# A change to a kernel

A Trainium2 kernel in raw Bass. Each change is traced through the code before it is run; then its result is given, and at the end why.

## The inputs

From the reference program:

~~~python
kernel_name = 'mk_metaformer_d1_conv_nhwc256_r2_303303'
~~~

The reference program's inputs, by name, type and shape:

~~~text
x: float32 [1, 64, 128, 128]
L0_conv_ln_w: float32 [64, 128, 128]
L0_conv_ln_b: float32 [64, 128, 128]
L0_conv_wq: float32 [128, 64]
L0_conv_wk: float32 [128, 64]
L0_conv_wv: float32 [128, 64]
L0_conv_wb: float32 [4, 64]
L0_conv_wg_w: float32 [128, 64]
L0_conv_wg_b: float32 [128]
L0_conv_wrep_w: float32 [64, 128]
L0_conv_wrep_b: float32 [64]
L0_ffn_Wg: float32 [128, 8]
L0_ffn_bg: float32 [8]
L0_ffn_W1: float32 [8, 128, 512]
L0_ffn_b1: float32 [8, 512]
L0_ffn_W2: float32 [8, 512, 128]
L0_ffn_b2: float32 [8, 128]
~~~

## The kernel

This version passes the check below. Parts that the changes do not touch are left out, as marked.

~~~python
from contextlib import ExitStack
import concourse.bass as bass
from concourse import mybir
P = 128
F32 = mybir.dt.float32
F32R = mybir.dt.float32r
F16 = mybir.dt.float16
I32 = mybir.dt.int32
ALU = mybir.AluOpType
ACT = mybir.ActivationFunctionType
AX_X = mybir.AxisListType.X
RSQRT_SEED = float(0x5F3759DF)
BIG = 3.0e38
class Chain:
    def __init__(self, engine, sem):
        self.engine, self.sem, self.count = engine, sem, 0
    def link(self, instruction):
        self.count += 1
        instruction.then_inc(self.sem, 1)
        self.engine.wait_ge(self.sem, self.count)
def wait(engine, sem, value):
    if isinstance(value, int) and value <= 0:
        return
    engine.wait_ge(sem, value)
def rsqrt(nc, chain, y, v, a, b):
    seed_bits = a.bitcast(I32)
    chain.link(nc.vector.tensor_scalar(seed_bits, v.bitcast(I32), 1, None, ALU.arith_shift_right))
    chain.link(nc.vector.tensor_scalar(y.bitcast(I32), seed_bits, -1.0, RSQRT_SEED, ALU.mult, ALU.add))
    for _ in range(3):
        chain.link(nc.vector.tensor_tensor(a, y, y, ALU.mult))
        chain.link(nc.vector.scalar_tensor_tensor(b, a, -0.5, v, ALU.mult, ALU.mult))
        chain.link(nc.vector.scalar_tensor_tensor(y, b, 1.5, y, ALU.add, ALU.mult))
def build(nc, x, ln_w, ln_b, wq, wk, wv, wb, wg_w, wg_b, wrep_w, wrep_b, Wg, bg, W1, b1, W2, b2, out):
    _, C, H, W = x.shape
    NH = wb.shape[0]
    HC = wq.shape[0]
    D = HC // NH
    HALF = H // 2
    R = 4
    UNITS = H // R
    NQ = R * W
    ROWSTATS = 6
    CH = 4
    CR = HALF // CH
    E, _, HID = W1.shape
    HB = HID // P
    TOKENS = C * H
    TILE = 256
    TILES = 2 * TOKENS // TILE + E - 1
    SLOTS = TILES * TILE
    ROW = W + 4
    NOWHERE = 1 << 20
    WPIECE = E * HID // UNITS
    assert W == P and H == P and 2 * C == P and HC == P and UNITS % 2 == 0
    with ExitStack() as ctx:
        def sb(name, shape, dt=F32):
            return ctx.enter_context(nc.sbuf_tensor(name, shape, dt))
        def psum(name, shape=(P, 512), dt=F32):
            return ctx.enter_context(nc.psum_tensor(name, list(shape), dt))
        def sem(name):
            return ctx.enter_context(nc.semaphore(name))
        xt = sb("xt", [P, HALF, W])
        lnw_sb = sb("lnw_sb", [P, 2, CR, W])
        lnb_sb = sb("lnb_sb", [P, 2, CR, W])
        identity = sb("identity", [P, P])
# ... lines 66 to 84 left out
        logit_scale = sb("logit_scale", [P, 1])
        bias_scale = sb("bias_scale", [P, 1])
        brep = sb("brep", [P, 1])
# ... lines 88 to 99 left out
        before = sb("before", [P, P])
# ... lines 101 to 117 left out
        def sba(name, shape, dt=F32):
            return attention_memory.enter_context(nc.sbuf_tensor(name, shape, dt))
        x1 = sba("x1", [P, HALF, W])
# ... lines 121 to 124 left out
        w4l = sba("w4l", [P, 2, 4, P], F32R)
# ... lines 126 to 128 left out
        wrep_h = sba("wrep_h", [P, P], F32R)
        wrep_l = sba("wrep_l", [P, P], F32R)
# ... lines 131 to 134 left out
        biasN = sba("biasN", [P, NH, P])
        xf = sba("xf", [P, NQ])
        xs = [sba(f"xs{p}", [P, NQ], F32R) for p in range(2)]
        qk = [[[sba(f"{n}{part}{p}", [P, NQ], F16) for p in range(2)] for part in "hl"] for n in "qk"]
        L = [sba(f"L{p}", [P, NH, R, P]) for p in range(2)]
        lmin = [sba(f"lmin{p}", [P, NH * R]) for p in range(2)]
# ... lines 141 to 144 left out
        gt = [sba(f"gt{p}", [P, R, HC]) for p in range(2)]
        turn = [sba(f"turn{k}", [P, 1]) for k in range(2)]
        rden = sba("rden", [P, 2, NH])
        on = sba("on", [P, 2, HC])
        og = [sba(f"og{p}", [P, R, HC]) for p in range(2)]
        ogT_h = sba("ogT_h", [P, NQ], F32R)
        ogT_l = sba("ogT_l", [P, NQ], F32R)
        attention_memory.close()
        def sbm(name, shape, dt=F32):
            return ctx.enter_context(nc.sbuf_tensor(name, shape, dt))
# ... lines 155 to 184 left out
        routed = nc.dram_tensor("routed", [SLOTS, ROW], F32, kind="Internal").ap()
        expert_out = nc.dram_tensor("expert_out", [2 * TOKENS + TILES, W], F32, kind="Internal").ap()
        S = [psum(f"S{h}") for h in range(NH)]
        PT = [psum(f"PT{i}") for i in range(2)]
        A = psum("A")
        B = psum("B")
        AB = [A, B]
# ... lines 192 to 214 left out
        xf_ready = sem("xf_ready")
        xs_high = sem("xs_high")
        xs_ready = sem("xs_ready")
        a_full = sem("a_full")
        a_high = sem("a_high")
        a_free = sem("a_free")
        tanh_done = sem("tanh_done")
        s_full = sem("s_full")
        logits_ready = sem("logits_ready")
        exp_done = sem("exp_done")
        pt_full = sem("pt_full")
        ph_ready = sem("ph_ready")
        pl_ready = sem("pl_ready")
        pv_done = sem("pv_done")
        b_free = sem("b_free")
        rden_ready = sem("rden_ready")
        on_ready = sem("on_ready")
        og_ready = sem("og_ready")
        ogt_full = sem("ogt_full")
        ogt_high = sem("ogt_high")
        oproj_done = sem("oproj_done")
# ... lines 236 to 284 left out
        NWDMA = 17
        def chunk(c):
            return slice(c * CR, (c + 1) * CR)
        block = ctx.enter_context(nc.Block())
        def attention_steps(engine, step):
            step(0, 0)
            step(1, 1)
            with engine.Fori(1, UNITS // 2) as g:
                step(2 * g, 0)
                step(2 * g + 1, 1)
            step(UNITS, 0)
            step(UNITS + 1, 1)
        def stages(s):
            if not isinstance(s, int):
                return True, True, True
            return s < UNITS, 1 <= s <= UNITS, s >= 2
        def rows(u, p):
            if isinstance(u, int):
                return slice((u // 2) * R, (u // 2) * R + R)
            g0 = (u - p) * (R // 2)
            return bass.ds(g0, R)
        def tile_steps(engine, step):
            assert TILES % 4 == 3
            step(-1, 1)
# ... lines 309 to 318 left out
        def tile_stages(s):
            if not isinstance(s, int):
                return True, True, True, True
            return s + 1 < TILES, 0 <= s < TILES, 1 <= s <= TILES, s >= 2
        def tile_at(t):
            return slice(t, t + 1) if isinstance(t, int) else bass.ds(t, 1)
        def expert_of(engine, t):
            at = slice(t, t + 1) if isinstance(t, int) else bass.ds(t, 1)
            return engine.value_load(tile_expert_i[0:1, at], min_val=0, max_val=E - 1)
        def pair_steps(engine, step):
            step(0, 0)
            step(1, 1)
            with engine.Fori(1, HALF // R // 2) as g:
                step(2 * g, 0)
                step(2 * g + 1, 1)
# ... lines 334 to 347 left out
        def power_of_two(chain, scale, square, bits, bits2):
            chain.link(nc.vector.tensor_scalar(bits, square.bitcast(I32), 23, None, ALU.arith_shift_right))
            chain.link(nc.vector.tensor_scalar(bits2, bits, -125.0, None, ALU.add))
            chain.link(nc.vector.tensor_scalar(bits, bits2, 1, None, ALU.arith_shift_right))
            chain.link(nc.vector.tensor_scalar(bits2, bits, -1.0, 141.0, ALU.mult, ALU.add))
            chain.link(nc.vector.tensor_scalar(scale.bitcast(I32), bits2, 23, None, ALU.arith_shift_left))
# ... lines 354 to 381 left out
            def load_rows(t, p):
                wait(sp, meta_kept, t - 1)
                sp.dma_start(rows_in[p][:], routed_v[t]).then_inc(rows_loaded[p], 16)
# ... lines 385 to 406 left out
        def _(pool):
# ... lines 408 to 412 left out
            for f in range(2):
                pool.dma_start(wb_sb[f * C:(f + 1) * C, f * NH:(f + 1) * NH], wb.rearrange("h c -> c h"),
                               allow_slow_non_contiguous=True).then_inc(wb_in, 16)
            chain.link(nc.gpsimd.memset(ones[:], 1.0))
            chain.link(nc.gpsimd.memset(bg_f[:], 0.0))
# ... lines 418 to 431 left out
            chain.link(nc.gpsimd.memset(blank[:], 0.0))
            nc.gpsimd.memset(blank[:, W + 1:W + 2], float(NOWHERE)).then_inc(const_ready, 1)
            def split_x1(s, p):
                one, _, _ = stages(s)
                if not one:
                    return
                if p == 0:
                    wait(pool, xs_ready, s)
                    nc.gpsimd.tensor_copy(xf[:].rearrange("p (r w) -> p r w", w=W), x1[:, rows(s, 0), :]).then_inc(xf_ready, 1)
                hi = slice(p * C, (p + 1) * C)
                lo = slice((1 - p) * C, (2 - p) * C)
                pool.wait_ge(xs_high, s + 1)
                nc.gpsimd.tensor_tensor(xs[p][lo], xf[hi], xs[p][hi], ALU.subtract).then_inc(xs_ready, 1)
            pool.wait_ge(x1_ready, CH)
            attention_steps(pool, split_x1)
            pool.wait_ge(hscale_ready, 1)
            for n in range(2):
                raw = w_raw[n][:].rearrange("p a r w -> p (a r w)")
                high, low = (t[:].rearrange("p e b d -> p (e b d)") for t in (w_h[n], w_l[n]))
                nc.gpsimd.tensor_scalar(raw, raw, hscale[:, n:n + 1], None, ALU.mult).then_inc(w_scaled, 1)
                pool.wait_ge(w_scaled, 2 * n + 1)
                nc.gpsimd.tensor_copy(high, raw).then_inc(w_scaled, 1)
                pool.wait_ge(w_scaled, 2 * n + 2)
                nc.gpsimd.tensor_tensor(low, raw, high, ALU.subtract).then_inc(w_split, 1)
            pool.wait_ge(blanked, 16)
            for k in range(2):
                pool.wait_ge(meta_ready, k + 1)
                for i in range(HALF):
                    pool.indirect_dma_start(routed, bass.IndirectOffsetOnAxis(ap=pos[k][:, i:i + 1], axis=0),
                                            pay[:, i, :], None).then_inc(scattered[k], 16)
            def send_rows(s, q, _=None):
                if isinstance(s, int) and s < 2:
                    return
                t, p = s - 2, q
                pool.wait_ge(yidx_ready, t + 1)
                pool.wait_ge(y_ready, t + 1)
                last_place = 2 * TOKENS - 1 + t
                for k in range(2):
                    pool.indirect_dma_start(
                        expert_out, bass.IndirectOffsetOnAxis(ap=yidx[p][:, k:k + 1], axis=0),
                        yo[p][:, k, :], None, bounds_check=last_place, oob_is_err=False).then_inc(y_sent[p], 16)
            tile_steps(pool, send_rows)
        @block.scalar
        def _(act):
# ... lines 476 to 485 left out
            nc.scalar.activation(wrep_ordered[:].rearrange("o (h c) -> o h c", h=NH),
                                 wrep_raw[:].rearrange("o (c h) -> o h c", h=NH), ACT.Copy).then_inc(wrep_reordered, 1)
            for n in range(3):
                chain.link(nc.scalar.activation(square_junk[:, 0:C], wraw[:, n, 0, :], ACT.Square,
# ... lines 490 to 503 left out
            def high_qk(u, p, n):
                act.wait_ge(a_full, 4 * u + n + 1)
                nc.scalar.activation(qk[n][0][p][:], A[:], ACT.Copy).then_inc(a_high, 1)
            def gate_and_high_v(u, p, half):
                act.wait_ge(a_full, 4 * u + 3 + half)
                if half == 0:
                    wait(act, og_ready, 2 * (u - 1))
                    wait(act, pv_done, 4 * (u - 1))
                av = A[:].rearrange("p (r s c) -> p r s c", r=2, s=2)
                nc.scalar.activation(gt[p][:, 2 * half:2 * half + 2, :], av[:, :, 1, :], ACT.Tanh,
                                     scale=0.5).then_inc(tanh_done, 1)
                for r in range(2):
                    last = nc.scalar.activation(vh[p][:, 2 * half + r, :, 0:D],
                                                av[:, r, 0, :].rearrange("p (h d) -> p h d", d=D), ACT.Copy)
                last.then_inc(a_high, 1)
            def high_p(u, i):
                n = 4 * u + i
                act.wait_ge(pt_full, n + 1)
                wait(act, pv_done, n - 1)
                nc.scalar.activation(ph[i % 2][:], PT[i % 2][:], ACT.Copy).then_inc(ph_ready, 1)
            def exponentials(u, p, pair):
                act.wait_ge(logits_ready, 2 * u + pair + 1)
                for h in (2 * pair, 2 * pair + 1):
                    for i in range(R):
                        last = nc.scalar.activation(L[p][:, h, i, :], L[p][:, h, i, :], ACT.Exp, scale=-1.0,
                                                    bias=lmin[p][:, h * R + i:h * R + i + 1])
                last.then_inc(exp_done, 1)
            def step(s, p):
                one, two, three = stages(s)
                if one:
                    act.wait_ge(xf_ready, s // 2 + 1 if isinstance(s, int) else (s - p) // 2 + 1)
                    wait(act, a_full, 4 * (s - 1))
                    hi = slice(p * C, (p + 1) * C)
                    nc.scalar.activation(xs[p][hi], xf[hi], ACT.Copy).then_inc(xs_high, 1)
                if three:
                    act.wait_ge(ogt_full, s - 1)
                    wait(act, oproj_done, s - 2)
                    nc.scalar.activation(ogT_h[:], B[:], ACT.Copy).then_inc(ogt_high, 1)
                if two:
                    high_p(s - 1, 0)
                    high_p(s - 1, 1)
                if one:
                    high_qk(s, p, 0)
                if two:
                    high_p(s - 1, 2)
                if one:
                    high_qk(s, p, 1)
                if two:
                    high_p(s - 1, 3)
                if one:
                    gate_and_high_v(s, p, 0)
                    exponentials(s, p, 0)
                    gate_and_high_v(s, p, 1)
                    exponentials(s, p, 1)
            attention_steps(act, step)
            act.wait_ge(ffn_in, 32)
            act.wait_ge(b_free, 4 * UNITS)
# ... lines 561 to 568 left out
            def stage_rows(g, p):
                act.wait_ge(xn_ready, 1)
                wait(act, stage_T, g - 1)
                nc.scalar.activation(stage[p][:], pay[:, bass.ds(g * R, R), 0:W], ACT.Copy).then_inc(staged, 1)
                act.wait_ge(stage_T, g + 1)
                wait(act, lg_full, g - 1)
                nc.scalar.activation(xnT[p][:], PT[p][:], ACT.Copy).then_inc(xnT_ready, 1)
            pair_steps(act, stage_rows)
            act.wait_ge(gap_ready, 1)
            nc.scalar.activation(gate_e[:], key[:], ACT.Exp).then_inc(gate_exp, 1)
            def tile_step(s, q, _=None):
                tokens, first, second, weighting = tile_stages(s)
                if tokens:
                    t, p = s + 1, 1 - q
                    act.wait_ge(fxT_full, t + 1)
                    nc.scalar.activation(fx_h[p][:], AB[p][:, 0:TILE], ACT.Copy).then_inc(fx_high, 1)
                if first:
                    t, p = s, q
# ... lines 587 to 606 left out
        def _(dve):
# ... lines 608 to 664 left out
            dve.wait_ge(bias_transposed, 1)
            nc.vector.tensor_copy(biasN[:].rearrange("p h k -> p (h k)"), S[0][:]).then_inc(setup_done, 1)
            dve.wait_ge(setup_done, 1)
            def low_qk(u, p, n):
                dve.wait_ge(a_high, 4 * u + n + 1)
                nc.vector.tensor_tensor(qk[n][1][p][:], A[:], qk[n][0][p][:], ALU.subtract).then_inc(a_free, 1)
            def low_v(u, p, half):
                dve.wait_ge(a_high, 4 * u + 3 + half)
                av = A[:].rearrange("p (r s c) -> p r s c", r=2, s=2)
                for r in range(2):
                    last = nc.vector.tensor_tensor(vl[p][:, 2 * half + r, :, 0:D],
                                                   av[:, r, 0, :].rearrange("p (h d) -> p h d", d=D),
                                                   vh[p][:, 2 * half + r, :, 0:D], ALU.subtract)
                last.then_inc(a_free, 1)
            def low_p(u, i):
                n = 4 * u + i
                dve.wait_ge(ph_ready, n + 1)
                nc.vector.tensor_tensor(pl[i % 2][:], PT[i % 2][:], ph[i % 2][:], ALU.subtract).then_inc(pl_ready, 1)
            def logits(u, p, pair):
                dve.wait_ge(s_full, 2 * u + pair + 1)
                wait(dve, pt_full, 4 * (u - 1))
                nc.vector.memset(turn[pair][:], 0.0)
                for h in (2 * pair, 2 * pair + 1):
                    for i in range(R):
                        last = nc.vector.tensor_tensor_reduce(
                            out=L[p][:, h, i, :], in0=S[h][:, i * P:(i + 1) * P], in1=biasN[:, h, :],
                            scale=logit_scale[:, 0:1], scalar=BIG, op0=ALU.add, op1=ALU.min,
                            accum_out=lmin[p][:, h * R + i:h * R + i + 1])
                last.then_inc(logits_ready, 1)
            def normalise(u, p, half):
                dve.wait_ge(pv_done, 4 * u + 2 * half + 2)
                ov = B[:, 0:2 * NH * (D + 1)].rearrange("p (r h d) -> p r h d", r=2, h=NH)
                wait(dve, og_ready, 2 * u + half)
                nc.vector.reciprocal(rden[:], ov[:, :, :, D]).then_inc(rden_ready, 1)
                dve.wait_ge(rden_ready, 2 * u + half + 1)
                nc.vector.tensor_tensor(on[:].rearrange("p r (h d) -> p r h d", d=D), ov[:, :, :, 0:D],
                                        rden[:].unsqueeze(3).broadcast_to([P, 2, NH, D]), ALU.mult).then_inc(b_free, 1)
                dve.wait_ge(b_free, 4 * u + half + 1)
                if half == 0:
                    wait(dve, ogt_full, u - 1)
                nc.vector.scalar_tensor_tensor(og[p][:, 2 * half:2 * half + 2, :], gt[p][:, 2 * half:2 * half + 2, :], 1.0,
                                               on[:], ALU.add, ALU.mult).then_inc(og_ready, 1)
            def step(s, p):
                one, two, three = stages(s)
                if three:
                    dve.wait_ge(ogt_high, s - 1)
                    nc.vector.tensor_tensor(ogT_l[:], B[:], ogT_h[:], ALU.subtract).then_inc(b_free, 1)
                if two:
                    low_p(s - 1, 0)
                if three:
                    dve.wait_ge(oproj_done, s - 1)
                    k = slice(p * C, (p + 1) * C)
                    dst = xt[k, rows(s - 2, p), :].rearrange("p r w -> p (r w)")
                    nc.vector.scalar_tensor_tensor(dst, B[k, :], brep[k, 0:1], dst, ALU.add, ALU.add).then_inc(b_free, 1)
                if two:
                    low_p(s - 1, 1)
                if one:
                    low_qk(s, p, 0)
                if two:
                    low_p(s - 1, 2)
                if one:
                    low_qk(s, p, 1)
                if two:
                    normalise(s - 1, 1 - p, 0)
                    low_p(s - 1, 3)
                if one:
                    low_v(s, p, 0)
                    logits(s, p, 0)
                    logits(s, p, 1)
                    low_v(s, p, 1)
                if two:
                    normalise(s - 1, 1 - p, 1)
            attention_steps(dve, step)
            dve.wait_ge(b_free, 4 * UNITS)
# ... lines 739 to 765 left out
            def collect_logits(g, p):
                dve.wait_ge(lg_full, g + 1)
                nc.vector.tensor_copy(lg[:, bass.ds(g * R, R), :], S[2 + p][:, 0:R * E].rearrange("p (i e) -> p i e", e=E)).then_inc(lg_ready, 1)
# ... lines 769 to 852 left out
            for c in range(CH):
                dve.wait_ge(y_in[c % 2], 64 * (c // 2 + 1))
                for k in range(2):
                    chain.link(nc.vector.tensor_tensor(xt[:, chunk(c), :], xt[:, chunk(c), :], yin[c % 2][:, k], ALU.add)) if k == 0 else \
                        nc.vector.tensor_tensor(xt[:, chunk(c), :], xt[:, chunk(c), :], yin[c % 2][:, k], ALU.add).then_inc(y_added, 1)
        @block.tensor
        def _(pe):
# ... lines 860 to 864 left out
            pe.wait_ge(wrep_reordered, 1)
            nc.tensor.transpose(PT[1][:, 0:C], wrep_ordered[:], identity[0:C, 0:C]).then_inc(wrep_transposed, 1)
            pe.wait_ge(rowvar_ready, 1)
            nc.tensor.matmul(B[:, 0:1], ones[:], gstat[:, 0:1], start=True, stop=True).then_inc(rowvar_summed, 1)
            pe.wait_ge(wb_in, 32)
            for i in range(HALF):
# ... lines 871 to 874 left out
            pe.wait_ge(sums_ready, 1)
            nc.tensor.matmul(B[:, 0:4], ones[:], sums[:, 0:4], start=True, stop=True).then_inc(squares_summed, 1)
            pe.wait_ge(biasT_ready, 1)
            for h in range(NH):
# ... lines 879 to 881 left out
            def project_qk(u, p, n):
                wait(pe, a_free, 4 * u + n)
                if n == 0:
                    pe.wait_ge(xs_ready, u + 1)
                nc.tensor.matmul(A[:], w4h[:, n, :], xs[p][:], start=True, stop=False)
                nc.tensor.matmul(A[:], w4l[:, p, n, :], xs[p][:], start=False, stop=True).then_inc(a_full, 1)
            def project_vg(u, p, half):
                pe.wait_ge(a_free, 4 * u + 2 + half)
                av = A[:].rearrange("p (r s c) -> p r s c", r=2, s=2)
                flags = dict(skip_group_check=True)
                for r in range(2):
                    i = 2 * half + r
                    xi = xs[p][:, i * P:(i + 1) * P]
                    nc.tensor.matmul(A[:, r * 256:(r + 1) * 256], xi, w4h[:, 2:4, :], start=r == 0, stop=False, **flags)
                    nc.tensor.matmul(A[:, r * 256:(r + 1) * 256], xi, w4l[:, p, 2:4, :], start=False, stop=False, **flags)
                for part in (bg_h, bg_l):
                    last = nc.tensor.matmul(av[:, :, 1, :], ones_r[:], part[:].unsqueeze(1).broadcast_to([P, 2, P]),
                                            start=False, stop=part is bg_l, **flags)
                last.then_inc(a_full, 1)
            def scores(u, p, pair):
                if pair == 0:
                    pe.wait_ge(a_free, 4 * u + 2)
                wait(pe, logits_ready, 2 * (u - 1) + pair + 1)
                (q_h, q_l), (k_h, k_l) = ([part[p] for part in qk[n]] for n in range(2))
                for i in range(R):
                    c = slice(i * P, (i + 1) * P)
                    for m, (a, b) in enumerate(((q_h, k_h), (q_h, k_l), (q_l, k_h))):
                        for h in (2 * pair, 2 * pair + 1):
                            d = slice(h * D, (h + 1) * D)
                            last = nc.tensor.matmul(S[h][:, c], a[d, c], b[d, c], start=m == 0, stop=m == 2)
                last.then_inc(s_full, 1)
            def transpose_p(u, p, i):
                n = 4 * u + i
                if i == 0:
                    pe.wait_ge(exp_done, 2 * u + 2)
                wait(pe, pl_ready, n - 1)
                for h in range(NH):
                    last = nc.tensor.transpose(PT[i % 2][:, h * P:(h + 1) * P], L[p][:, h, i, :], identity[:])
                last.then_inc(pt_full, 1)
            def values(u, p, i):
                n = 4 * u + i
                pe.wait_ge(pl_ready, n + 1)
                if i == 0:
                    pe.wait_ge(a_free, 4 * u + 4)
                if i % 2 == 0:
                    wait(pe, b_free, 4 * u + i // 2)
                for h in range(NH):
                    k = slice(h * P, (h + 1) * P)
                    o = ((i % 2) * NH + h) * (D + 1)
                    dst = B[:, o:o + D + 1]
                    nc.tensor.matmul(dst, ph[i % 2][:, k], vh[p][:, i, h, :], start=True, stop=False)
                    nc.tensor.matmul(dst, ph[i % 2][:, k], vl[p][:, i, h, :], start=False, stop=False)
                    last = nc.tensor.matmul(dst, pl[i % 2][:, k], vh[p][:, i, h, :], start=False, stop=True)
                last.then_inc(pv_done, 1)
            def step(s, p):
                one, two, three = stages(s)
                if three:
                    pe.wait_ge(og_ready, 2 * (s - 1))
                    for i in range(R):
                        last = nc.tensor.transpose(B[:, i * P:(i + 1) * P], og[p][:, i, :], identity[:])
                    last.then_inc(ogt_full, 1)
                if two:
                    transpose_p(s - 1, 1 - p, 0)
                if three:
                    pe.wait_ge(b_free, 4 * (s - 2) + 3)
                    nc.tensor.matmul(B[:], wrep_h[:], ogT_h[:], start=True, stop=False)
                    nc.tensor.matmul(B[:], wrep_h[:], ogT_l[:], start=False, stop=False)
                    nc.tensor.matmul(B[:], wrep_l[:], ogT_h[:], start=False, stop=True).then_inc(oproj_done, 1)
                if two:
                    transpose_p(s - 1, 1 - p, 1)
                if one:
                    project_qk(s, p, 0)
                if two:
                    values(s - 1, 1 - p, 0)
                    transpose_p(s - 1, 1 - p, 2)
                if one:
                    project_qk(s, p, 1)
                if two:
                    values(s - 1, 1 - p, 1)
                    transpose_p(s - 1, 1 - p, 3)
                if one:
                    project_vg(s, p, 0)
                    scores(s, p, 0)
                    project_vg(s, p, 1)
                    scores(s, p, 1)
                if two:
                    values(s - 1, 1 - p, 2)
                    values(s - 1, 1 - p, 3)
            attention_steps(pe, step)
            pe.wait_ge(b_free, 4 * UNITS)
            pe.wait_ge(wsq_ready, 1)
            nc.tensor.matmul(A[:, 0:2], ones[:], wsq[:], start=True, stop=True).then_inc(wsq_summed, 1)
            pe.wait_ge(small_in, 16 * (E + 3))
            nc.tensor.matmul(B[:, E:2 * E], ones[0:1, :], bgate_row[:], start=True, stop=True).then_inc(bgate_spread, 1)
            pe.wait_ge(b1_summing, 1)
            nc.tensor.matmul(B[:, 0:1], ones[:], b1_sum[:], start=True, stop=True).then_inc(b1_summed, 1)
            def gate_logits(g, p):
                pe.wait_ge(staged, g + 1)
                wait(pe, xnT_ready, g - 1)
                for i in range(R):
                    last = nc.tensor.transpose(PT[p][:, i * P:(i + 1) * P], stage[p][:, i, :], identity[:])
                last.then_inc(stage_T, 1)
                pe.wait_ge(xnT_ready, g + 1)
                wait(pe, lg_ready, g - 1)
                for i in range(R):
                    last = nc.tensor.matmul(S[2 + p][:, i * E:(i + 1) * E], xnT[p][:, i * P:(i + 1) * P], wg_sb[:], start=True, stop=True)
                last.then_inc(lg_full, 1)
            pair_steps(pe, gate_logits)
            pe.wait_ge(totals_ready, 1)
            nc.tensor.matmul(B[:, 0:E], before[:], picked[:, HALF - 1, :], start=True, stop=True).then_inc(totals_summed, 1)
            nc.tensor.matmul(B[:, E:2 * E], ones[:], picked[:, HALF - 1, :], start=True, stop=True).then_inc(totals_summed, 1)
            w1_h, w1_l, w2_h, w2_l = (w[:].rearrange("p e b d -> p (e b d)") for w in (w_h[0], w_l[0], w_h[1], w_l[1]))
            def tile_step(s, q, e_second=None):
# ... lines 995 to 1038 left out
INPUTS = ["x", "L0_conv_ln_w", "L0_conv_ln_b", "L0_conv_wq", "L0_conv_wk", "L0_conv_wv", "L0_conv_wb", "L0_conv_wg_w",
          "L0_conv_wg_b", "L0_conv_wrep_w", "L0_conv_wrep_b", "L0_ffn_Wg", "L0_ffn_bg", "L0_ffn_W1", "L0_ffn_b1",
          "L0_ffn_W2", "L0_ffn_b2"]
def kernel(**inputs):
# ... lines 1043 to 1046 left out
    arrays, args = {}, []
    for name in INPUTS:
        a = np.ascontiguousarray(inputs[name])
        arrays[f"in_{name}"] = a
        args.append(nc.dram_tensor(f"in_{name}", a.shape, mybir.dt.from_np(a.dtype), kind="ExternalInput").ap())
    out = nc.dram_tensor("out", list(inputs["x"].shape), F32, kind="ExternalOutput").ap()
# ... lines 1053 to 1056 left out
~~~

## The check

Each version is built for the chip and then run in the instruction-level simulator with its race detector on. The run must end, and the outputs must be finite and agree with the reference within bounds. A version can fail by a data race, a semaphore race, a deadlock, NaN or inf, wrong values, a read of memory that it has not written, or a refusal by the build. The simulator fills memory that was never written with NaN and refuses most reads of bytes that still belong to an earlier tile. The race detector takes semaphore waits and drains, with what follows from them, as order. Queue order serves between TensorE's matmuls and transposes, except in the row-tile case below; on another engine it does not order a compute instruction's write after an earlier compute instruction's read, whatever the distance. It also counts as data races, when nothing orders them, two engines on one PSUM bank and 32-partition quadrant, reads included; two matmuls from different row tiles of one tiling mode into one bank and quadrant; and two Pool instructions in which different Q7 cores both read or both write the same 16 partitions, the cores being counted from each operand's start partition. A wait on an engine's compute instruction covers its earlier compute instructions. Most reads of SBUF or PSUM bytes last written under another tensor's name are refused, padding included.

## Change 1, to the kernel above

~~~diff
--- before.py
+++ after.py
@@ -144,8 +144,8 @@
         vl = [sba(f"vl{p}", [P, R, NH, D + 1], F16) for p in range(2)]
         gt = [sba(f"gt{p}", [P, R, HC]) for p in range(2)]
         turn = [sba(f"turn{k}", [P, 1]) for k in range(2)]
-        rden = sba("rden", [P, 2, NH])
-        on = sba("on", [P, 2, HC])
+        rden = [sba(f"rden{k}", [P, 2, NH]) for k in range(2)]
+        on = [sba(f"on{k}", [P, 2, HC]) for k in range(2)]
         og = [sba(f"og{p}", [P, R, HC]) for p in range(2)]
         ogT_h = sba("ogT_h", [P, NQ], F32R)
         ogT_l = sba("ogT_l", [P, NQ], F32R)
@@ -215,20 +215,24 @@
         xf_ready = sem("xf_ready")
         xs_high = sem("xs_high")
         xs_ready = sem("xs_ready")
-        a_full = sem("a_full")
-        a_high = sem("a_high")
-        a_free = sem("a_free")
-        tanh_done = sem("tanh_done")
         s_full = sem("s_full")
+        qk_full = sem("qk_full")
+        qk_high = sem("qk_high")
+        qk_low = sem("qk_low")
+        vg_full = sem("vg_full")
+        vg_high = sem("vg_high")
+        vg_low = sem("vg_low")
+        norm_done = sem("norm_done")
+        og_part = sem("og_part")
+        ogt_low = sem("ogt_low")
+        res_done = sem("res_done")
         logits_ready = sem("logits_ready")
         exp_done = sem("exp_done")
         pt_full = sem("pt_full")
         ph_ready = sem("ph_ready")
         pl_ready = sem("pl_ready")
         pv_done = sem("pv_done")
-        b_free = sem("b_free")
         rden_ready = sem("rden_ready")
-        on_ready = sem("on_ready")
         og_ready = sem("og_ready")
         ogt_full = sem("ogt_full")
         ogt_high = sem("ogt_high")
@@ -286,18 +290,20 @@
         def chunk(c):
             return slice(c * CR, (c + 1) * CR)
         block = ctx.enter_context(nc.Block())
-        def attention_steps(engine, step):
-            step(0, 0)
-            step(1, 1)
-            with engine.Fori(1, UNITS // 2) as g:
+        FIRST = 6
+        LAST = UNITS + 3
+        def attention_steps(step, engine):
+            for s in range(FIRST):
+                step(s, s % 2)
+            with engine.Fori(FIRST // 2, UNITS // 2) as g:
                 step(2 * g, 0)
                 step(2 * g + 1, 1)
-            step(UNITS, 0)
-            step(UNITS + 1, 1)
-        def stages(s):
-            if not isinstance(s, int):
-                return True, True, True
-            return s < UNITS, 1 <= s <= UNITS, s >= 2
+            for s in range(UNITS, LAST):
+                step(s, s % 2)
+        def unit(s, p, delay, operation, *args):
+            u = s - delay
+            if not isinstance(u, int) or 0 <= u < UNITS:
+                operation(u, (p + delay) % 2, *args)
         def rows(u, p):
             if isinstance(u, int):
                 return slice((u // 2) * R, (u // 2) * R + R)
@@ -431,19 +437,30 @@
                                       allow_small_or_imprecise_dtypes=True))
             chain.link(nc.gpsimd.memset(blank[:], 0.0))
             nc.gpsimd.memset(blank[:, W + 1:W + 2], float(NOWHERE)).then_inc(const_ready, 1)
-            def split_x1(s, p):
-                one, _, _ = stages(s)
-                if not one:
-                    return
+            def copy_x1(u, p):
                 if p == 0:
-                    wait(pool, xs_ready, s)
-                    nc.gpsimd.tensor_copy(xf[:].rearrange("p (r w) -> p r w", w=W), x1[:, rows(s, 0), :]).then_inc(xf_ready, 1)
+                    wait(pool, xs_ready, u)
+                    nc.gpsimd.tensor_copy(xf[:].rearrange("p (r w) -> p r w", w=W), x1[:, rows(u, 0), :]).then_inc(xf_ready, 1)
+            def low_x(u, p):
                 hi = slice(p * C, (p + 1) * C)
                 lo = slice((1 - p) * C, (2 - p) * C)
-                pool.wait_ge(xs_high, s + 1)
+                pool.wait_ge(xs_high, u + 1)
                 nc.gpsimd.tensor_tensor(xs[p][lo], xf[hi], xs[p][hi], ALU.subtract).then_inc(xs_ready, 1)
+            def gate(u, p, half):
+                pool.wait_ge(norm_done, 2 * u + half + 1)
+                if half == 0:
+                    wait(pool, ogt_full, u - 1)
+                k = slice(2 * half, 2 * half + 2)
+                nc.gpsimd.tensor_tensor(og[p][:, k, :], gt[p][:, k, :], on[half][:], ALU.mult).then_inc(og_part, 1)
+                pool.wait_ge(og_part, 2 * u + half + 1)
+                nc.gpsimd.tensor_tensor(og[p][:, k, :], og[p][:, k, :], on[half][:], ALU.add).then_inc(og_ready, 1)
+            def step(s, p):
+                unit(s, p, 0, copy_x1)
+                unit(s, p, 3, gate, 0)
+                unit(s, p, 3, gate, 1)
+                unit(s, p, 0, low_x)
             pool.wait_ge(x1_ready, CH)
-            attention_steps(pool, split_x1)
+            attention_steps(step, pool)
             pool.wait_ge(hscale_ready, 1)
             for n in range(2):
                 raw = w_raw[n][:].rearrange("p a r w -> p (a r w)")
@@ -501,63 +518,57 @@
                 if c + 2 < CH:
                     for f in range(2):
                         act.dma_start(lnb_sb[f * C:(f + 1) * C, c % 2], lbv[f, :, chunk(c + 2), :]).then_inc(lnb_in[c % 2], 16)
+            def high_x(u, p):
+                act.wait_ge(xf_ready, (u - p) // 2 + 1)
+                wait(act, vg_full, 2 * (u - 1))
+                hi = slice(p * C, (p + 1) * C)
+                nc.scalar.activation(xs[p][hi], xf[hi], ACT.Copy).then_inc(xs_high, 1)
             def high_qk(u, p, n):
-                act.wait_ge(a_full, 4 * u + n + 1)
-                nc.scalar.activation(qk[n][0][p][:], A[:], ACT.Copy).then_inc(a_high, 1)
+                act.wait_ge(qk_full, 2 * u + n + 1)
+                if n == 0:
+                    wait(act, s_full, 2 * (u - 1))
+                nc.scalar.activation(qk[n][0][p][:], A[:], ACT.Copy).then_inc(qk_high, 1)
             def gate_and_high_v(u, p, half):
-                act.wait_ge(a_full, 4 * u + 3 + half)
-                if half == 0:
-                    wait(act, og_ready, 2 * (u - 1))
-                    wait(act, pv_done, 4 * (u - 1))
+                act.wait_ge(vg_full, 2 * u + half + 1)
+                wait(act, og_ready, 2 * (u - 2) + half + 1)
                 av = A[:].rearrange("p (r s c) -> p r s c", r=2, s=2)
-                nc.scalar.activation(gt[p][:, 2 * half:2 * half + 2, :], av[:, :, 1, :], ACT.Tanh,
-                                     scale=0.5).then_inc(tanh_done, 1)
+                nc.scalar.activation(gt[p][:, 2 * half:2 * half + 2, :], av[:, :, 1, :], ACT.Tanh, scale=0.5)
                 for r in range(2):
                     last = nc.scalar.activation(vh[p][:, 2 * half + r, :, 0:D],
                                                 av[:, r, 0, :].rearrange("p (h d) -> p h d", d=D), ACT.Copy)
-                last.then_inc(a_high, 1)
-            def high_p(u, i):
-                n = 4 * u + i
-                act.wait_ge(pt_full, n + 1)
-                wait(act, pv_done, n - 1)
+                last.then_inc(vg_high, 1)
+            def high_p(u, p, i):
+                act.wait_ge(pt_full, 4 * u + i + 1)
+                wait(act, pv_done, 4 * u + i - 1)
                 nc.scalar.activation(ph[i % 2][:], PT[i % 2][:], ACT.Copy).then_inc(ph_ready, 1)
-            def exponentials(u, p, pair):
-                act.wait_ge(logits_ready, 2 * u + pair + 1)
-                for h in (2 * pair, 2 * pair + 1):
-                    for i in range(R):
-                        last = nc.scalar.activation(L[p][:, h, i, :], L[p][:, h, i, :], ACT.Exp, scale=-1.0,
-                                                    bias=lmin[p][:, h * R + i:h * R + i + 1])
+            def exponentials(u, p, h):
+                act.wait_ge(logits_ready, 4 * u + h + 1)
+                for i in range(R):
+                    last = nc.scalar.activation(L[p][:, h, i, :], L[p][:, h, i, :], ACT.Exp, scale=-1.0,
+                                                bias=lmin[p][:, h * R + i:h * R + i + 1])
                 last.then_inc(exp_done, 1)
+            def high_og(u, p):
+                act.wait_ge(ogt_full, u + 1)
+                wait(act, oproj_done, u)
+                nc.scalar.activation(ogT_h[:], B[:], ACT.Copy).then_inc(ogt_high, 1)
             def step(s, p):
-                one, two, three = stages(s)
-                if one:
-                    act.wait_ge(xf_ready, s // 2 + 1 if isinstance(s, int) else (s - p) // 2 + 1)
-                    wait(act, a_full, 4 * (s - 1))
-                    hi = slice(p * C, (p + 1) * C)
-                    nc.scalar.activation(xs[p][hi], xf[hi], ACT.Copy).then_inc(xs_high, 1)
-                if three:
-                    act.wait_ge(ogt_full, s - 1)
-                    wait(act, oproj_done, s - 2)
-                    nc.scalar.activation(ogT_h[:], B[:], ACT.Copy).then_inc(ogt_high, 1)
-                if two:
-                    high_p(s - 1, 0)
-                    high_p(s - 1, 1)
-                if one:
-                    high_qk(s, p, 0)
-                if two:
-                    high_p(s - 1, 2)
-                if one:
-                    high_qk(s, p, 1)
-                if two:
-                    high_p(s - 1, 3)
-                if one:
-                    gate_and_high_v(s, p, 0)
-                    exponentials(s, p, 0)
-                    gate_and_high_v(s, p, 1)
-                    exponentials(s, p, 1)
-            attention_steps(act, step)
+                unit(s, p, 2, exponentials, 3)
+                unit(s, p, 1, gate_and_high_v, 0)
+                unit(s, p, 2, high_p, 0)
+                unit(s, p, 0, high_x)
+                unit(s, p, 2, high_p, 1)
+                unit(s, p, 1, gate_and_high_v, 1)
+                unit(s, p, 3, high_og)
+                unit(s, p, 1, exponentials, 0)
+                unit(s, p, 0, high_qk, 0)
+                unit(s, p, 1, exponentials, 1)
+                unit(s, p, 0, high_qk, 1)
+                unit(s, p, 2, high_p, 2)
+                unit(s, p, 2, high_p, 3)
+                unit(s, p, 1, exponentials, 2)
+            attention_steps(step, act)
             act.wait_ge(ffn_in, 32)
-            act.wait_ge(b_free, 4 * UNITS)
+            act.wait_ge(res_done, UNITS)
             for n in range(2):
                 raw = w_raw[n][:].rearrange("p a r w -> p (a r w)")
                 last = nc.scalar.activation(w_h[n][:].rearrange("p e b d -> p (e b d)"), raw, ACT.Square,
@@ -666,76 +677,66 @@
             nc.vector.tensor_copy(biasN[:].rearrange("p h k -> p (h k)"), S[0][:]).then_inc(setup_done, 1)
             dve.wait_ge(setup_done, 1)
             def low_qk(u, p, n):
-                dve.wait_ge(a_high, 4 * u + n + 1)
-                nc.vector.tensor_tensor(qk[n][1][p][:], A[:], qk[n][0][p][:], ALU.subtract).then_inc(a_free, 1)
+                dve.wait_ge(qk_high, 2 * u + n + 1)
+                nc.vector.tensor_tensor(qk[n][1][p][:], A[:], qk[n][0][p][:], ALU.subtract).then_inc(qk_low, 1)
             def low_v(u, p, half):
-                dve.wait_ge(a_high, 4 * u + 3 + half)
+                dve.wait_ge(vg_high, 2 * u + half + 1)
                 av = A[:].rearrange("p (r s c) -> p r s c", r=2, s=2)
                 for r in range(2):
                     last = nc.vector.tensor_tensor(vl[p][:, 2 * half + r, :, 0:D],
                                                    av[:, r, 0, :].rearrange("p (h d) -> p h d", d=D),
                                                    vh[p][:, 2 * half + r, :, 0:D], ALU.subtract)
-                last.then_inc(a_free, 1)
-            def low_p(u, i):
-                n = 4 * u + i
-                dve.wait_ge(ph_ready, n + 1)
+                last.then_inc(vg_low, 1)
+            def low_p(u, p, i):
+                dve.wait_ge(ph_ready, 4 * u + i + 1)
                 nc.vector.tensor_tensor(pl[i % 2][:], PT[i % 2][:], ph[i % 2][:], ALU.subtract).then_inc(pl_ready, 1)
-            def logits(u, p, pair):
-                dve.wait_ge(s_full, 2 * u + pair + 1)
-                wait(dve, pt_full, 4 * (u - 1))
-                nc.vector.memset(turn[pair][:], 0.0)
-                for h in (2 * pair, 2 * pair + 1):
-                    for i in range(R):
-                        last = nc.vector.tensor_tensor_reduce(
-                            out=L[p][:, h, i, :], in0=S[h][:, i * P:(i + 1) * P], in1=biasN[:, h, :],
-                            scale=logit_scale[:, 0:1], scalar=BIG, op0=ALU.add, op1=ALU.min,
-                            accum_out=lmin[p][:, h * R + i:h * R + i + 1])
+            def logits(u, p, h):
+                if h % 2 == 0:
+                    dve.wait_ge(s_full, 2 * u + h // 2 + 1)
+                    if h == 0:
+                        wait(dve, pt_full, 4 * (u - 1))
+                    nc.vector.memset(turn[h // 2][:], 0.0)
+                for i in range(R):
+                    last = nc.vector.tensor_tensor_reduce(
+                        out=L[p][:, h, i, :], in0=S[h][:, i * P:(i + 1) * P], in1=biasN[:, h, :],
+                        scale=logit_scale[:, 0:1], scalar=BIG, op0=ALU.add, op1=ALU.min,
+                        accum_out=lmin[p][:, h * R + i:h * R + i + 1])
                 last.then_inc(logits_ready, 1)
             def normalise(u, p, half):
                 dve.wait_ge(pv_done, 4 * u + 2 * half + 2)
                 ov = B[:, 0:2 * NH * (D + 1)].rearrange("p (r h d) -> p r h d", r=2, h=NH)
-                wait(dve, og_ready, 2 * u + half)
-                nc.vector.reciprocal(rden[:], ov[:, :, :, D]).then_inc(rden_ready, 1)
+                wait(dve, og_ready, 2 * u + half - 1)
+                nc.vector.reciprocal(rden[half][:], ov[:, :, :, D]).then_inc(rden_ready, 1)
                 dve.wait_ge(rden_ready, 2 * u + half + 1)
-                nc.vector.tensor_tensor(on[:].rearrange("p r (h d) -> p r h d", d=D), ov[:, :, :, 0:D],
-                                        rden[:].unsqueeze(3).broadcast_to([P, 2, NH, D]), ALU.mult).then_inc(b_free, 1)
-                dve.wait_ge(b_free, 4 * u + half + 1)
-                if half == 0:
-                    wait(dve, ogt_full, u - 1)
-                nc.vector.scalar_tensor_tensor(og[p][:, 2 * half:2 * half + 2, :], gt[p][:, 2 * half:2 * half + 2, :], 1.0,
-                                               on[:], ALU.add, ALU.mult).then_inc(og_ready, 1)
+                nc.vector.tensor_tensor(on[half][:].rearrange("p r (h d) -> p r h d", d=D), ov[:, :, :, 0:D],
+                                        rden[half][:].unsqueeze(3).broadcast_to([P, 2, NH, D]), ALU.mult).then_inc(norm_done, 1)
+            def low_og(u, p):
+                dve.wait_ge(ogt_high, u + 1)
+                nc.vector.tensor_tensor(ogT_l[:], B[:], ogT_h[:], ALU.subtract).then_inc(ogt_low, 1)
+            def residual(u, p):
+                dve.wait_ge(oproj_done, u + 1)
+                k = slice(p * C, (p + 1) * C)
+                dst = xt[k, rows(u, p), :].rearrange("p r w -> p (r w)")
+                nc.vector.scalar_tensor_tensor(dst, B[k, :], brep[k, 0:1], dst, ALU.add, ALU.add).then_inc(res_done, 1)
             def step(s, p):
-                one, two, three = stages(s)
-                if three:
-                    dve.wait_ge(ogt_high, s - 1)
-                    nc.vector.tensor_tensor(ogT_l[:], B[:], ogT_h[:], ALU.subtract).then_inc(b_free, 1)
-                if two:
-                    low_p(s - 1, 0)
-                if three:
-                    dve.wait_ge(oproj_done, s - 1)
-                    k = slice(p * C, (p + 1) * C)
-                    dst = xt[k, rows(s - 2, p), :].rearrange("p r w -> p (r w)")
-                    nc.vector.scalar_tensor_tensor(dst, B[k, :], brep[k, 0:1], dst, ALU.add, ALU.add).then_inc(b_free, 1)
-                if two:
-                    low_p(s - 1, 1)
-                if one:
-                    low_qk(s, p, 0)
-                if two:
-                    low_p(s - 1, 2)
-                if one:
-                    low_qk(s, p, 1)
-                if two:
-                    normalise(s - 1, 1 - p, 0)
-                    low_p(s - 1, 3)
-                if one:
-                    low_v(s, p, 0)
-                    logits(s, p, 0)
-                    logits(s, p, 1)
-                    low_v(s, p, 1)
-                if two:
-                    normalise(s - 1, 1 - p, 1)
-            attention_steps(dve, step)
-            dve.wait_ge(b_free, 4 * UNITS)
+                unit(s, p, 2, low_p, 0)
+                unit(s, p, 1, logits, 1)
+                unit(s, p, 2, low_p, 1)
+                unit(s, p, 1, low_v, 1)
+                unit(s, p, 3, low_og)
+                unit(s, p, 1, logits, 2)
+                unit(s, p, 0, low_qk, 0)
+                unit(s, p, 3, residual)
+                unit(s, p, 1, logits, 3)
+                unit(s, p, 0, low_qk, 1)
+                unit(s, p, 2, normalise, 0)
+                unit(s, p, 2, low_p, 2)
+                unit(s, p, 2, low_p, 3)
+                unit(s, p, 0, logits, 0)
+                unit(s, p, 2, normalise, 1)
+                unit(s, p, 0, low_v, 0)
+            attention_steps(step, dve)
+            dve.wait_ge(res_done, UNITS)
             chain.count = 0
             chain.sem = dve_step2
             chain.link(nc.vector.memset(pay[:, :, W + 2:ROW], 0.0))
@@ -880,13 +881,18 @@
             last.then_inc(bias_transposed, 1)
             pe.wait_ge(setup_done, 1)
             def project_qk(u, p, n):
-                wait(pe, a_free, 4 * u + n)
                 if n == 0:
+                    wait(pe, vg_low, 2 * u)
                     pe.wait_ge(xs_ready, u + 1)
+                else:
+                    pe.wait_ge(qk_low, 2 * u + 1)
                 nc.tensor.matmul(A[:], w4h[:, n, :], xs[p][:], start=True, stop=False)
-                nc.tensor.matmul(A[:], w4l[:, p, n, :], xs[p][:], start=False, stop=True).then_inc(a_full, 1)
+                nc.tensor.matmul(A[:], w4l[:, p, n, :], xs[p][:], start=False, stop=True).then_inc(qk_full, 1)
             def project_vg(u, p, half):
-                pe.wait_ge(a_free, 4 * u + 2 + half)
+                if half == 0:
+                    pe.wait_ge(qk_low, 2 * u + 2)
+                else:
+                    pe.wait_ge(vg_low, 2 * u + 1)
                 av = A[:].rearrange("p (r s c) -> p r s c", r=2, s=2)
                 flags = dict(skip_group_check=True)
                 for r in range(2):
@@ -897,11 +903,11 @@
                 for part in (bg_h, bg_l):
                     last = nc.tensor.matmul(av[:, :, 1, :], ones_r[:], part[:].unsqueeze(1).broadcast_to([P, 2, P]),
                                             start=False, stop=part is bg_l, **flags)
-                last.then_inc(a_full, 1)
+                last.then_inc(vg_full, 1)
             def scores(u, p, pair):
                 if pair == 0:
-                    pe.wait_ge(a_free, 4 * u + 2)
-                wait(pe, logits_ready, 2 * (u - 1) + pair + 1)
+                    pe.wait_ge(qk_low, 2 * u + 2)
+                wait(pe, logits_ready, 4 * (u - 1) + 2 * pair + 2)
                 (q_h, q_l), (k_h, k_l) = ([part[p] for part in qk[n]] for n in range(2))
                 for i in range(R):
                     c = slice(i * P, (i + 1) * P)
@@ -911,20 +917,20 @@
                             last = nc.tensor.matmul(S[h][:, c], a[d, c], b[d, c], start=m == 0, stop=m == 2)
                 last.then_inc(s_full, 1)
             def transpose_p(u, p, i):
-                n = 4 * u + i
                 if i == 0:
-                    pe.wait_ge(exp_done, 2 * u + 2)
-                wait(pe, pl_ready, n - 1)
+                    pe.wait_ge(exp_done, 4 * u + 4)
+                wait(pe, pl_ready, 4 * u + i - 1)
                 for h in range(NH):
                     last = nc.tensor.transpose(PT[i % 2][:, h * P:(h + 1) * P], L[p][:, h, i, :], identity[:])
                 last.then_inc(pt_full, 1)
             def values(u, p, i):
-                n = 4 * u + i
-                pe.wait_ge(pl_ready, n + 1)
+                pe.wait_ge(pl_ready, 4 * u + i + 1)
+                if i % 2 == 0:
+                    pe.wait_ge(vg_low, 2 * u + i // 2 + 1)
                 if i == 0:
-                    pe.wait_ge(a_free, 4 * u + 4)
-                if i % 2 == 0:
-                    wait(pe, b_free, 4 * u + i // 2)
+                    wait(pe, res_done, u)
+                if i == 2:
+                    pe.wait_ge(norm_done, 2 * u + 1)
                 for h in range(NH):
                     k = slice(h * P, (h + 1) * P)
                     o = ((i % 2) * NH + h) * (D + 1)
@@ -933,42 +939,35 @@
                     nc.tensor.matmul(dst, ph[i % 2][:, k], vl[p][:, i, h, :], start=False, stop=False)
                     last = nc.tensor.matmul(dst, pl[i % 2][:, k], vh[p][:, i, h, :], start=False, stop=True)
                 last.then_inc(pv_done, 1)
+            def transpose_og(u, p):
+                pe.wait_ge(og_ready, 2 * u + 2)
+                for i in range(R):
+                    last = nc.tensor.transpose(B[:, i * P:(i + 1) * P], og[p][:, i, :], identity[:])
+                last.then_inc(ogt_full, 1)
+            def project_out(u, p):
+                pe.wait_ge(ogt_low, u + 1)
+                nc.tensor.matmul(B[:], wrep_h[:], ogT_h[:], start=True, stop=False)
+                nc.tensor.matmul(B[:], wrep_h[:], ogT_l[:], start=False, stop=False)
+                nc.tensor.matmul(B[:], wrep_l[:], ogT_h[:], start=False, stop=True).then_inc(oproj_done, 1)
             def step(s, p):
-                one, two, three = stages(s)
-                if three:
-                    pe.wait_ge(og_ready, 2 * (s - 1))
-                    for i in range(R):
-                        last = nc.tensor.transpose(B[:, i * P:(i + 1) * P], og[p][:, i, :], identity[:])
-                    last.then_inc(ogt_full, 1)
-                if two:
-                    transpose_p(s - 1, 1 - p, 0)
-                if three:
-                    pe.wait_ge(b_free, 4 * (s - 2) + 3)
-                    nc.tensor.matmul(B[:], wrep_h[:], ogT_h[:], start=True, stop=False)
-                    nc.tensor.matmul(B[:], wrep_h[:], ogT_l[:], start=False, stop=False)
-                    nc.tensor.matmul(B[:], wrep_l[:], ogT_h[:], start=False, stop=True).then_inc(oproj_done, 1)
-                if two:
-                    transpose_p(s - 1, 1 - p, 1)
-                if one:
-                    project_qk(s, p, 0)
-                if two:
-                    values(s - 1, 1 - p, 0)
-                    transpose_p(s - 1, 1 - p, 2)
-                if one:
-                    project_qk(s, p, 1)
-                if two:
-                    values(s - 1, 1 - p, 1)
-                    transpose_p(s - 1, 1 - p, 3)
-                if one:
-                    project_vg(s, p, 0)
-                    scores(s, p, 0)
-                    project_vg(s, p, 1)
-                    scores(s, p, 1)
-                if two:
-                    values(s - 1, 1 - p, 2)
-                    values(s - 1, 1 - p, 3)
-            attention_steps(pe, step)
-            pe.wait_ge(b_free, 4 * UNITS)
+                unit(s, p, 0, project_qk, 0)
+                unit(s, p, 2, transpose_p, 2)
+                unit(s, p, 3, project_out)
+                unit(s, p, 2, transpose_p, 3)
+                unit(s, p, 0, project_qk, 1)
+                unit(s, p, 2, values, 0)
+                unit(s, p, 2, values, 1)
+                unit(s, p, 0, scores, 0)
+                unit(s, p, 2, values, 2)
+                unit(s, p, 0, project_vg, 0)
+                unit(s, p, 2, values, 3)
+                unit(s, p, 1, transpose_p, 0)
+                unit(s, p, 1, transpose_p, 1)
+                unit(s, p, 0, project_vg, 1)
+                unit(s, p, 2, transpose_og)
+                unit(s, p, 0, scores, 1)
+            attention_steps(step, pe)
+            pe.wait_ge(res_done, UNITS)
             pe.wait_ge(wsq_ready, 1)
             nc.tensor.matmul(A[:, 0:2], ones[:], wsq[:], start=True, stop=True).then_inc(wsq_summed, 1)
             pe.wait_ge(small_in, 16 * (E + 3))
~~~

### Trace

1. Hunks in order.
- `rden`, `on` become one buffer per half: about 1 KiB more per partition.
- `a_full`, `a_high`, `a_free`, `b_free`, `tanh_done`, `on_ready` give way to ten single-purpose semaphores.
- `attention_steps`: steps 0–5 static, `Fori(3, 16)` for 6–31, steps 32–34 static; `unit` sets `u = s - delay`, parity `(p + delay) % 2`.
- Pool: `copy_x1`, `low_x`, new `gate` (reads `gt`, `on`, `og`; writes `og`).
- ACT: new waits, `exponentials` per head, new order.
- DVE: `logits` per head, gating removed from `normalise`, `low_og`, `residual`.
- PE: new waits for A, B, S, PT; `transpose_og`, `project_out`; new order.

2. Ranges. `UNITS = 128 // 4 = 32`, `LAST = 35`; step 34 with delay 3 gives u = 31, so `res_done` reaches 32 for the three closing waits. In the loop the least u is 3, and the least wait values stay positive (`ogt_full, u - 1` = 2). `rows(3, 1)` gives `(3-1)*2 = 4`, equal to the static `(3//2)*4`. Increment order matches the counts: `logits` 0 of u in step u, heads 1–3 in step u+1; `exponentials` 0–2 in step u+1, head 3 first in u+2; `low_v` 0 last in step u, `low_v` 1 in u+1.

3. Does a wait cycle exist? The waits that cross step boundaries, for s = 10:
- PE `transpose_p(9,0)` needs `exp_done` 40: ACT's first call of step 11, needing `logits_ready` 40 from the ninth DVE call of step 10. Reachable.
- PE `project_vg(10,1)` needs `vg_low` 21, DVE's last call of step 10, needing `vg_high` 21 from ACT step 11, which waits `og_ready` 17: `gate(8,0)` in Pool step 11, needing `norm_done` 17 (DVE step 10, earlier) and `ogt_full` 7 (PE step 8).
- PE `transpose_og(8)` needs `og_ready` 18: `gate(8,1)`, needing `normalise(8,1)`, needing `pv_done` 36 from `values(8,3)`, earlier in PE step 10.
- PE step 11 `project_qk(11,0)` needs `vg_low` 22 and `xs_ready` 12; `high_x(11)` follows `high_p(9,0)`, fed by PE step 10.
- `values(9,0)` needs `res_done` 9: `residual(8)` follows `low_qk(11,0)` and `project_out(8)`, both earlier on their chains.
- `values(9,2)` needs `pl_ready` 39: `high_p(9,2)` follows `high_qk(11,1)`, fed by `project_qk(11,1)` earlier.
Every chain points backwards. The first and last steps only drop calls whose unit does not exist; waits at or below zero go through `wait`. No cycle appears.

4. Bank A. Writers alternate with readers: `vg_low, 2 * u` before q, `qk_low, 2 * u + 1` before k, `qk_low, 2 * u + 2` before vg 0, `vg_low, 2 * u + 1` before vg 1. Each DVE read waits on ACT's last read (`qk_high`, `vg_high`), which covers the Tanh. ACT and DVE never share the bank unordered.

5. Bank B. `values(u,0)` waits `res_done, u`; `values(u,2)` waits `norm_done, 2 * u + 1`; `transpose_og` waits `og_ready, 2 * u + 2`, which follows `norm_done` 2u+2; `project_out` waits `ogt_low`, which follows `ogt_high`; `residual` waits `oproj_done`. `ogT_h` is rewritten after `oproj_done, u`, and `ogT_l` inherits that through `ogt_high`. The chain is whole.

6. S, L, PT. `scores` waits `logits_ready` 4(u−1)+2 and 4u, the last readers of its two banks. `logits(u,0)` waits `pt_full, 4 * (u - 1)`, the last transpose of `L[p]` from u−2, itself after `exp_done`, which also frees `lmin[p]`; later heads follow that wait. `turn[0]` memsets are ordered through `s_full` and `logits_ready`. PT, `ph`, `pl` keep the counts n±1.

7. `xs`, `qk`, `gt`, `vh`, `vl`. `high_x` waits `vg_full, 2 * (u - 1)`, the last read of `xs[p]` by u−2, which also follows `low_x(u-2)`. `high_qk` waits `s_full, 2 * (u - 1)`. The removed `pv_done` wait in `gate_and_high_v` is replaced by `og_ready, 2 * (u - 2) + half + 1`: that gate follows `norm_done`, which follows `pv_done` 4(u−2)+2·half+2, so `vh`, `vl` and `gt` are free. `gate` sees `gt` through `norm_done`, `pv_done`, `vg_low`, `vg_high`.

8. `rden`, `on`, `og`. `og_ready, 2 * u + half - 1` is `gate(u-1, half)`, the last reader of `on[half]`, itself after the last read of `rden[half]`. Both are written before any read. `gate` takes fp32 SBUF operands only, legal for Pool; `gt*on + on` equals `(gt+1)*on`. The add waits `og_part`; half 0 waits `ogt_full, u - 1`. By bytes, nothing is open.

9. Pool neighbours. `low_x` uses 64-partition operands: for p = 1 it reads `xf[64:128]` and `xs[1][64:128]`, so counted from the start partition cores 0–3 read partitions 64–127; for p = 0 cores 0–3 write `xs[0][64:128]`. `gate` and `copy_x1` span all 128, with cores 4–7 on 64–127. The check counts two unordered Pool instructions whose different cores both read, or both write, the same 16 partitions; as worded it names partitions, reads included, not bytes. The Trainium skill, GPSIMD Engine Reference, states that consecutive Pool instructions are no barrier between cores, so each pair needs a wait.
- `low_x(s-1)` then `copy_x1(s)`: `wait(pool, xs_ready, u)` orders them.
- `low_x(s-1)` then `gate(s-3,0)` in an odd step: `normalise(s-3,0)` follows `low_qk(s-1,1)` on DVE, which follows `xs_ready` s. Ordered.
- `copy_x1(s)` then `low_x(s)`: `xf_ready`, then `xs_high`.
- `gate(s-3,1)` then `low_x(s)`: the multiply is covered by `og_part`; the add only increments `og_ready`, and Pool never waits on it.

10. Does `pool.wait_ge(xs_high, u + 1)` imply that add? Step 3: the add gives `og_ready` 2; `low_x(3)` waits `xs_high` 4. Before `high_x(3)` ACT has waited on `logits_ready` 8 (DVE step 2, before `normalise(0,1)`), `vg_full` 5 and `pt_full` 5 (PE step 2, before `transpose_og(0)`, the first PE wait on `og_ready` 2), `og_ready` 1 (`gate(0,0)` only), `xf_ready` 2 and `vg_full` 4. ACT's own wait on `og_ready` 2 sits in `gate_and_high_v(2,1)`, after `high_x(3)`. So the add (core 4 reading `og[0]`, `on[1]` on partitions 64–79) and `low_x(3)` (core 0 reading partitions 64–79) have no order. Step 4 repeats it with writes: `og[1]` by core 4, `xs[0][64:80]` by core 0. It recurs through step 31. In the earlier version every Pool pair was chained by waits.

11. Left out: `kernel`, `row_statistics`, `tile_step`, `tile_steps` and some allocations are partly unprinted; the space total cannot be formed and growth is small.

12. Weighing. No deadlock, count error or byte-level hazard was found. The one open place is the Pool pair of step 10, unordered on every schedule and first met at step 3. The doubt is whether the rule also requires common bytes; if so the version would pass. Forecast: a data race between `gate(0,1)`'s add and `low_x(3)`.

Verdict before the run: it fails with a data race (chance of passing: 24 in 100).

### Result

The version failed with a data race.

~~~text
RaceCondition: Serialization hazard (Pool instruction with Q7 core 4 reading SBUF partitions 64-79 then Pool instruction with Q7 core 0 reading SBUF partitions 64-79): the earlier instruction is Pool instruction #41 and engine Pool is only synchronized with Pool instructions through #40 when the current instruction issues; two Q7 cores both reading, or both writing, the same 16 SBUF partitions at the same time can corrupt data and hang the Pool engine (seen on trn2 hardware). Make the Pool engine wait for the earlier instruction's completion before it issues the current one.
Earlier instruction:
I-224 :  PL TensorTensor wait:S[og_part]>=2 out=[dt.float32@og0_set+256:[[512, 128], [1, 256]]] in=[dt.float32@og0_set+256:[[512, 128], [1, 256]], dt.float32@on1_set:[[256, 128], [1, 256]]] op=AluOpType.add  update:S[og_ready]++1
Current instruction:
I-226 :  PL TensorTensor wait:S[xs_high]>=4 out=[dt.float32r@xs1_set:[[512, 64], [1, 512]]] in=[dt.float32@xf_set+32768:[[512, 64], [1, 512]], dt.float32r@xs1_set+32768:[[512, 64], [1, 512]]] op=AluOpType.subtract  update:S[xs_ready]++1
~~~

## Trying a fix

Step 10 of the trace found this. I-224 is the add of `gate(0, 1)` at `og_part` 2, and I-226 is `low_x(3)` at `xs_high` 4. Cores 4 and 0 both read partitions 64-79. `low_x` has to wait for `og_ready` of that add.

~~~diff
--- before.py
+++ after.py
@@ -445,4 +445,5 @@
                 hi = slice(p * C, (p + 1) * C)
                 lo = slice((1 - p) * C, (2 - p) * C)
+                wait(pool, og_ready, 2 * (u - 2))
                 pool.wait_ge(xs_high, u + 1)
                 nc.gpsimd.tensor_tensor(xs[p][lo], xf[hi], xs[p][hi], ALU.subtract).then_inc(xs_ready, 1)
~~~

In step u the last add before `low_x(u)` is `gate(u - 3, 1)`, which brings `og_ready` to 2 * (u - 2). The helper skips the wait for u up to 2, and in the loop u starts at 6. The add is already issued and depends on nothing later, so no deadlock arises. The other Pool pairs recount as ordered. A fault beyond Pool instruction #41 that the stop hid remains the main risk, judged small. Chance of passing: 88 in 100.

The patched version passed the check.

The run confirms that the wait closes the race and that the check finds no second fault or deadlock behind it; the patched version was not run on a chip. The patch cures the fault and gives up only the overlap of `low_x` with the preceding add. "The other Pool pairs recount as ordered" is false: the add of `gate(u,0)` and the multiply of `gate(u,1)` have no order, but use the same core on each 16 partitions. The same holds in an even step s from 4 to 30 for `copy_x1(s)` and the multiply of `gate(s-3,0)`.

## Why change 1 failed

The deciding rule comes from the check and the message: different cores both reading, or both writing, the same 16 partitions need a wait, even with no common bytes. In the earlier kernel the same subtract had only the `xf` copy and other subtracts beside it, chained through `xs_ready`, `xf_ready` and `xs_high`.

The message says that such a pair can corrupt data and hang the Pool engine, as seen on trn2 hardware.

The trace in hindsight. Steps 9 and 10 decided it.

One phrase in step 9 is false: "each pair needs a wait". The add of `gate(u,0)` and the multiply of `gate(u,1)` use the same core on each 16 partitions and stay unordered in the patched version.

Step 10's list of ACT waits omits `pv_done` 3, which PE gives in step 2 before `transpose_og(0)`, so the finding holds. Its "every Pool pair was chained" holds for the attention loop but is false as worded: after the loop, the `low` subtract for n = 0 only increments `w_split`, and the `tensor_scalar` for n = 1 follows it with no wait between them. Both use the same core on each 16 partitions and they share no bytes, so the check does not count that pair. The Pool setup lines are partly left out.

The result settles the doubt of step 12: common bytes are not required. The failing run stopped before the write-write pair at kernel step 4; the same wait orders it, and the patched version passed.

To carry over. When work is moved onto Pool beside an instruction whose operands start at a different partition, map cores to partitions from each operand's start. Then check that a completion wait separates every pair in which different cores both read or both write the same 16 partitions, even on different tensors.
